# A change to a kernel

A Trainium2 kernel in Tile for eight cores. Each change is traced through the code before it is run; then its result is given, and at the end why.

## The inputs

From the reference program:

~~~python
kernel_name = 'mk_adj_preln_d2_adj_128_7e5ce6'
_drawn_inputs = setup_float32
def setup_float32(seed: int = 0):
    np.random.seed(seed)
    _w = jnp.asarray
    def _rec_inputs():
        import jax
        import jax.numpy as jnp
        _gk = jax.random.key(0)
        x = -0.000929 + 1 * jax.random.normal(jax.random.fold_in(_gk, 1), (3327, 128), jnp.float32)
        _w = (1.0 + jnp.arange(3327, dtype=jnp.float32)) ** -0.5
        _w = _w / _w.mean()
        _pij = jnp.clip(0.00120228 * _w[:, None] * _w[None, :], 0.0, 1.0)
        _a = jax.random.uniform(jax.random.fold_in(_gk, 2), (3327, 3327)) < _pij
        _a = jnp.logical_or(_a, jnp.eye(3327, dtype=bool))
        _af = _a.astype(jnp.float32)
        _af = _af * jax.random.uniform(jax.random.fold_in(_gk, 3), (3327, 3327), jnp.float32, 0.05, 1)
        adj = _af
        return x, adj
    x, adj = _rec_inputs()
    def _L0_gnn_setup():
        import jax, jax.numpy as jnp
        import numpy as np
        N = 8192
        F = 128
        key = jax.random.key(0)
        k1, k2, k3 = jax.random.split(key, 3)
        x = jax.random.normal(k1, (N, F), dtype=jnp.float32)
        adj = jax.random.uniform(k2, (N, N), dtype=jnp.float32)
        limit = float(np.sqrt(6.0 / (F + F)))
        weight = jax.random.uniform(k3, (F, F), dtype=jnp.float32, minval=-limit, maxval=limit)
        return {'x': x, 'adj': adj, 'weight': weight}
    _L0_gnn_all = _L0_gnn_setup()
    _L0_gnn_in = {k: v for k, v in _L0_gnn_all.items() if k in ('weight', )}
    del _L0_gnn_all
    def _L1_gnn_setup():
        import jax, jax.numpy as jnp
        import numpy as np
        N = 1024
        D = 128
        H = 8
        key = jax.random.key(0)
        ks = jax.random.split(key, 7)
        s = (D * H) ** (-0.5)
        return {'x': jax.random.normal(ks[0], (N, D), dtype=jnp.float32), 'spatial_encoding': jax.random.normal(ks[1], (N, N), dtype=jnp.float32), 'edge_encoding': jax.random.normal(ks[2], (N, N), dtype=jnp.float32), 'Wq': jax.random.normal(ks[3], (D * H, D), dtype=jnp.float32) * s, 'Wk': jax.random.normal(ks[4], (D * H, D), dtype=jnp.float32) * s, 'Wv': jax.random.normal(ks[5], (D * H, D), dtype=jnp.float32) * s, 'Wo': jax.random.normal(ks[6], (D, D * H), dtype=jnp.float32) * s}
    _L1_gnn_all = _L1_gnn_setup()
    _L1_gnn_in = {k: v for k, v in _L1_gnn_all.items() if k in ('Wq', 'Wk', 'Wv', 'Wo', )}
    del _L1_gnn_all
    return {
        "x": x,
        "adj": adj,
        "L0_gnn_weight": _L0_gnn_in["weight"],
        "L1_gnn_Wq": _L1_gnn_in["Wq"],
        "L1_gnn_Wk": _L1_gnn_in["Wk"],
        "L1_gnn_Wv": _L1_gnn_in["Wv"],
        "L1_gnn_Wo": _L1_gnn_in["Wo"],
    }
def setup_float32(seed=0):
    import zlib
    import numpy as np
    out = dict(_drawn_inputs(seed))
    spreads = {}
    factors = {'L1_gnn_Wq': 8.0, 'L1_gnn_Wk': 8.0, 'L1_gnn_Wv': 6.345, 'L1_gnn_Wo': 8.0}
    for name, (base, spread) in spreads.items():
        noise = np.random.default_rng([zlib.crc32(name.encode()), seed]).standard_normal(out[name].shape)
        drawn = base * np.exp(spread * noise) if base else spread * noise
        out[name] = jnp.asarray(drawn.astype(out[name].dtype))
    for name, factor in factors.items():
        out[name] = (out[name] * factor).astype(out[name].dtype)
    return out
def setup_inputs():
    return {k: jnp.asarray(v).astype(jnp.bfloat16) for k, v in setup_float32(0).items()}
~~~

## The kernel

This version passes the check below.

~~~python
from contextlib import ExitStack
import concourse.bass as bass
from concourse import mybir
from concourse.masks import make_identity
AF = mybir.ActivationFunctionType
ALU = mybir.AluOpType
AX = mybir.AxisListType
BF = mybir.dt.bfloat16
F32 = mybir.dt.float32
I32 = mybir.dt.int32
ET = mybir.EngineType
PSUM = bass.MemoryType.PSUM
N = 3327
NP = 3328
T = 26
HD = 16
SC = 128.0 ** -0.5
GROUPS = [list(range(8))]
LX = 3568
PIECES = [1, 1, 1, 1, 2, 2, 3, 3, 4, 4, 4]
S_MAX = 40.0
L_LO, L_HI = 1e-10, 1e30
def input_shard_spec():
    return {}
def rows(t):
    return 128 if t < T - 1 else 127
def kernel(tc, ins, outs):
    nc = tc.nc
    x, adj, w0 = ins["x"], ins["adj"], ins["L0_gnn_weight"]
    wq, wk, wv, wo = (ins["L1_gnn_W" + c] for c in "qkvo")
    out = outs[0]
    pid = nc.partition_id()
    row_m = pid * 416
    row_l = nc.s_assert_within(pid * 416 + 415 - (pid + 1) // 8, 0, N - 1)
    row_x = nc.s_assert_within(pid * 416 - (pid + 7) // 8, 0, N - 1)
    starts = [sum(PIECES[:k]) for k in range(len(PIECES))]
    e_dram = [nc.dram_tensor("e_dram%d" % k, [n, 128, NP], BF) for k, n in enumerate(PIECES)]
    def e_of(t):
        k = max(k for k in range(len(PIECES)) if starts[k] <= t)
        return e_dram[k][t - starts[k]]
    ctx = ExitStack()
    with ctx:
        const = ctx.enter_context(tc.tile_pool(name="const", bufs=1))
        ident = const.tile([128, 128], BF, name="ident")
        make_identity(nc, ident[:])
        identf = const.tile([128, 128], F32, name="identf")
        make_identity(nc, identf[:])
        epsc = const.tile([128, 1], F32, name="epsc")
        nc.vector.memset(epsc[:], -0.5)
        hmask = const.tile([128, HD], F32, name="hmask")
        nmask = const.tile([128, 1], F32, name="nmask")
        iz = const.tile([128, 384], BF, name="iz")
        izv = const.tile([128, 272], BF, name="izv")
        izo = const.tile([128, 272], BF, name="izo")
        qT = const.tile([128, LX], BF, name="qT")
        kT = const.tile([128, LX], BF, name="kT")
        gq = const.tile([128, 27, HD, 8], BF, name="gq")
        gk = const.tile([128, 27, HD, 8], BF, name="gk")
        gv = const.tile([128, 8, 417], BF, name="gv")
        wvT = const.tile([128, 8, 128], BF, name="wvT")
        xT = const.tile([128, 417], BF, name="xT")
        vsb = const.tile([128, HD, T, 9], BF, name="vsb")
        wot = const.tile([128, 8, 128], BF, name="wot")
        ohat = const.tile([128, 8, 417], BF, name="ohat")
        oT = const.tile([128, 417], BF, name="oT")
        xx = const.tile([105, 4, 128], F32, name="xx")
        esb = const.tile([128, T, 416], BF, name="esb")
        ex = const.tile([104, 8, 128], BF, name="ex")
        okc = const.tile([128, 12], F32, name="okc")
        ep = ctx.enter_context(tc.tile_pool(name="ep", bufs=4))
        e_tiles = {}
        def load_e(pr, t):
            e = ep.tile([128, NP], BF, name="e")
            nc.sync.dma_start(e[0:rows(t), :], e_of(t)[0:rows(t), :])
            e_tiles[pr, t] = e
        with tc.tile_pool(name="p0", bufs=1) as p0, tc.tile_pool(name="p0w", bufs=2) as p0w, \
                tc.tile_pool(name="ps0", bufs=6, space=PSUM) as ps0, \
                tc.tile_pool(name="ps1", bufs=2, space=PSUM) as ps1, \
                tc.manual_schedule(engines={ET.PE, ET.Activation, ET.DVE, ET.Pool}):
            adjw = p0.tile([105, 4, 4, 832], BF, name="adjw")
            nc.gpsimd.memset(adjw[:, 3, :, 831:832], 0.0)
            xw = p0.tile([105, 4, 128], BF, name="xw")
            for c in range(4):
                n = 832 if c < 3 else 831
                nc.sync.dma_start(adjw[0:103, c, :, 0:n], adj[bass.ds(row_m, 412), 832 * c:832 * c + n].rearrange("(p k) m -> p k m", k=4))
            for c in range(4):
                n, m0 = 832 if c < 3 else 831, 832 * c
                nc.scalar.dma_start(adjw[103:104, c, 0:3, 0:n], adj[bass.ds(row_m + 412, 3), m0:m0 + n].rearrange("(p k) m -> p k m", p=1))
                nc.scalar.dma_start(adjw[103:104, c, 3:4, 0:n], adj[bass.ds(row_l, 1), m0:m0 + n].rearrange("(p k) m -> p k m", p=1))
                nc.gpsimd.dma_start(adjw[104:105, c, :, 0:n], adj[bass.ds(row_x, 1), m0:m0 + n].unsqueeze(1).to_broadcast([1, 4, n]))
            nc.gpsimd.dma_start(xw[103:104, 0:3, :], x[bass.ds(row_m + 412, 3), :].rearrange("(p k) f -> p k f", p=1))
            nc.gpsimd.dma_start(xw[103:104, 3:4, :], x[bass.ds(row_l, 1), :].rearrange("(p k) f -> p k f", p=1))
            nc.gpsimd.dma_start(xw[104:105], x[bass.ds(row_x, 1), :].unsqueeze(1).to_broadcast([1, 4, 128]))
            nc.gpsimd.dma_start(xw[0:103], x[bass.ds(row_m, 412), :].rearrange("(p k) f -> p k f", k=4))
            wn = {}
            for nm, w in (("q", wq), ("k", wk), ("v", wv)):
                wn[nm] = p0.tile([128, 8, 128], BF, name="wn" + nm)
                nc.sync.dma_start(wn[nm][:], w[:, :].rearrange("(b p) f -> p b f", p=128))
            w0s = p0.tile([128, 128], BF, name="w0s")
            nc.sync.dma_start(w0s[:], w0[:, :])
            won = p0.tile([128, 128, 8], BF, name="won")
            nc.sync.dma_start(won[:], wo[:, :].rearrange("c (j h) -> c j h", h=8))
            nc.gpsimd.memset(iz[:], 0.0)
            nc.gpsimd.tensor_copy(iz[:, 128:256], ident[:])
            nc.gpsimd.tensor_copy(izv[:], iz[:, bass.ds(112 - 16 * pid, 272)])
            nc.gpsimd.tensor_copy(izo[:], iz[:, bass.ds(16 * pid, 272)])
            nc.gpsimd.memset(ex[96:104, :, :], 0.0)
            nc.gpsimd.memset(vsb[:, :, :, 8:9], 1.0)
            spin = p0.tile([128, 512], BF, name="spin")
            nc.vector.memset(spin[:], 1.0)
            pw = ps1.tile([128, 512], F32, name="pw", tag="a")
            for k in range(11):
                nc.tensor.matmul(pw[:], lhsT=spin[:, 0:128], rhs=spin[:], start=True, stop=True)
            nc.vector.tensor_reduce(hmask[:], identf[:].rearrange("p (i h) -> p i h", h=8), AX.X, ALU.add)
            nc.vector.tensor_scalar(nmask[:], identf[:, 127:128], -1.0, 1.0, ALU.mult, ALU.add)
            def pool_rsqrt(dst, src):
                nc.gpsimd.tensor_tensor(dst, src, epsc[0:105, :].to_broadcast([105, 4]), ALU.pow)
            def ln_stats(src):
                st = p0w.tile([105, 4, 6], F32, name="st")
                mv = p0w.tile([105, 4, 2], F32, name="mv")
                rs = p0w.tile([105, 4], F32, name="rs")
                for k in range(4):
                    nc.vector.bn_stats(st[:, k, :], src[:, k, :])
                for k in range(4):
                    nc.vector.bn_aggr(mv[:, k, :], st[:, k, :])
                nc.vector.tensor_scalar_add(mv[:, :, 1], mv[:, :, 1], 1e-5)
                pool_rsqrt(rs[:], mv[:, :, 1])
                return mv, rs
            def ln_apply(dst, src, mv, rs):
                for k in range(4):
                    nc.vector.tensor_scalar(dst[:, k, :], src[:, k, :], mv[:, k, 0:1], rs[:, k:k + 1], ALU.subtract, ALU.mult)
            dgp = p0.tile([105, 4, 4], F32, name="dgp")
            junk = p0.tile([105, 832], BF, name="junk")
            adjT = p0.tile([104, 32, 420], BF, name="adjT")
            pas = {}
            def degree(c):
                nc.vector.tensor_reduce(dgp[:, 0:2, c], adjw[:, c, 0:2, :], AX.X, ALU.add)
                for k in (2, 3):
                    nc.scalar.activation(junk[:], adjw[:, c, k, :], AF.Copy, accum_out=dgp[:, k, c:c + 1])
            def turn(v):
                pa = ps0.tile([104, 2, 4, 106], BF, name="pa", tag="tr")
                for u in (2 * v, 2 * v + 1):
                    for k in range(4):
                        nc.tensor.transpose(pa[:, u - 2 * v, k, 0:105], adjw[:, u // 8, k, 416 * (u // 4 % 2) + u % 4:416 * (u // 4 % 2) + 416:4], ident[0:105, 0:105])
                pas[v] = pa
            def keep(v, act=False):
                cp = nc.scalar.copy if act else nc.vector.tensor_copy
                cp(adjT[:, 2 * v:2 * v + 2, :].rearrange("m u (k p) -> m u k p", k=4), pas[v][:, :, :, 0:105])
            def expand(t2):
                pe = ps0.tile([128, 2, 4, 104], BF, name="pe", tag="tr")
                for t in (t2, t2 + 1):
                    for k in range(4):
                        a = 0
                        while a < 128:
                            c, o = divmod(128 * t + a, 832)
                            n = min(128 - a, 832 - o)
                            nc.tensor.transpose(pe[a:a + n, t - t2, k, :], adjw[0:104, c, k, o:o + n], ident[0:104, 0:104])
                            a += n
                nc.scalar.activation(esb[:, t2:t2 + 2, :].rearrange("m t (p k) -> m t k p", k=4), pe[:], AF.Exp, scale=2.0)
            def send(k0, k1):
                with tc.collective(replica_groups=GROUPS, shared_outs=[e_dram[k][:, :, :] for k in range(k0, k1)], sems=k1 - k0) as cc:
                    incs = []
                    for kk in range(k0, k1 + 1):
                        if kk < k1:
                            incs.append(sum(cc.remote_dma_broadcast_einops(
                                e_dram[kk][t].rearrange("p (r n) -> p r n", r=8), esb[:, starts[kk] + t, :],
                                remote_sem=cc.sems[kk - k0], repeat="R p n -> S p R n") for t in range(PIECES[kk])))
                        if kk > k0:
                            cc.wait_inc(cc.sems[kk - 1 - k0], incs[kk - 1 - k0], acquire=[e_dram[kk - 1][:, :, :]])
            hw = p0.tile([105, 4, 128], BF, name="hw")
            mv, rs = ln_stats(xw)
            degree(0)
            for v in range(4):
                turn(v)
            keep(0)
            keep(1, True)
            ln_apply(hw, xw, mv, rs)
            degree(1)
            for v in range(4, 8):
                turn(v)
            keep(4, True)
            degree(2)
            keep(2)
            keep(3)
            keep(7, True)
            for v in range(8, 12):
                turn(v)
            degree(3)
            dinw = p0.tile([105, 4], F32, name="dinw")
            nc.vector.tensor_reduce(dinw[:], dgp[:], AX.X, ALU.add)
            nc.vector.tensor_scalar_add(dinw[:], dinw[:], 1.0 + 1e-8)
            pool_rsqrt(dinw[:], dinw[:])
            keep(5)
            keep(6)
            keep(9, True)
            keep(11, True)
            for v in range(12, 16):
                turn(v)
            hsw = p0.tile([105, 4, 128], BF, name="hsw")
            for k in range(4):
                nc.vector.tensor_scalar(hsw[:, k, :], hw[:, k, :], 0.0, dinw[:, k:k + 1], ALU.max, ALU.mult)
            hsa = p0.tile([104, 8, 512], BF, name="hsa")
            with tc.collective(replica_groups=GROUPS, shared_outs=[hsa[:]], sems=1) as cc:
                (recv,) = cc.sems
                inc = cc.remote_dma_broadcast_einops(hsa[:], hsw[0:104].rearrange("p k f -> p (k f)"), remote_sem=recv, repeat="R p f -> S p R f")
                cc.wait_inc(recv, inc, acquire=[hsa[:]])
            for v in (8, 10, 12, 14):
                keep(v)
            for v in (13, 15):
                keep(v, True)
            for t2 in range(0, 2, 2):
                expand(t2)
            send(0, 2)
            wT = {}
            for nm in "qkv":
                pz = ps0.tile([128, 8, 128], BF, name="pz", tag="tr")
                for b in range(8):
                    nc.tensor.transpose(pz[:, b, :], wn[nm][:, b, :], ident[:])
                wT[nm] = wvT if nm == "v" else p0.tile([128, 8, 128], BF, name="wT" + nm)
                nc.vector.tensor_copy(wT[nm][:], pz[:].rearrange("f b q -> f (b q)").rearrange("f (j h) -> f h j", h=8))
            pz = ps0.tile([128, 8, 128], BF, name="pz", tag="tr")
            for h in range(8):
                nc.tensor.transpose(pz[:, h, :], won[:, :, h], ident[:])
            nc.vector.tensor_copy(wot[:], pz[:])
            for t2 in range(2, 10, 2):
                expand(t2)
            pag = ps1.tile([128, 420], F32, name="pag", tag="a")
            for k in range(4):
                nc.tensor.matmul(pag[:, 105 * k:105 * k + 105], lhsT=hsw[:, k, :], rhs=ident[0:105, 0:105],
                                 start=(k == 0), stop=False, skip_group_check=True)
            for u in range(32):
                nc.tensor.matmul(pag[:], lhsT=hsa[:, u // 4, 128 * (u % 4):128 * (u % 4) + 128], rhs=adjT[:, u, :], start=False, stop=(u == 31), skip_group_check=True)
            agT = p0.tile([128, 420], BF, name="agT")
            nc.vector.tensor_copy(agT[:], pag[:])
            po = ps1.tile([105, 4, 128], F32, name="po", tag="a")
            for k in range(4):
                nc.tensor.matmul(po[:, k, :], lhsT=agT[:, 105 * k:105 * k + 105], rhs=w0s[:], start=True, stop=True)
            for k in range(4):
                nc.scalar.activation(xx[:, k, :], po[:, k, :], AF.Relu, scale=dinw[:, k:k + 1])
            for k in range(4):
                nc.vector.tensor_add(xx[:, k, :], xx[:, k, :], xw[:, k, :])
            h2 = p0.tile([105, 4, 128], BF, name="h2")
            mv, rs = ln_stats(xx)
            ln_apply(h2, xx, mv, rs)
            for t2 in range(10, T, 2):
                expand(t2)
            for t in range(2):
                load_e(0, t)
            send(2, len(PIECES))
            ph = ps1.tile([128, 4, 106], BF, name="ph", tag="a")
            for k in range(4):
                nc.tensor.transpose(ph[:, k, 0:105], h2[:, k, :], ident[0:105, 0:105])
            nc.vector.tensor_scalar_max(xT[:, 1:417].rearrange("f (p k) -> f k p", k=4), ph[:, :, 0:104], 0.0)
            nc.vector.tensor_scalar_max(xT[:, 0:1], ph[:, 0, 104:105], 0.0)
            def project(nm, g, acts):
                pl = ps1.tile([128, 8, HD], F32, name="pl", tag="a")
                for h in range(8):
                    pg = ps0.tile([128, 417], F32, name="pg", tag="tr")
                    nc.tensor.matmul(pg[:], lhsT=wT[nm][:, h, :], rhs=xT[:], start=True, stop=True)
                    cp = nc.scalar.copy if h in acts else nc.vector.tensor_copy
                    cp(g[:, 0:26, :, h].rearrange("j t i -> j i t"), pg[:, 0:416].rearrange("j (i t) -> j i t", i=HD))
                for h in range(8):
                    nc.tensor.matmul(pl[:, h, :], lhsT=wT[nm][:, h, :], rhs=xT[:, 26:417:26], start=True, stop=True)
                nc.vector.tensor_copy(g[:, 26, :, :].rearrange("j i h -> j h i"), pl[:])
            def lay(g, dst, cp):
                for t0 in range(0, 27, 8):
                    n = min(8, 27 - t0)
                    pt = ps0.tile([128, 8, 128], BF, name="pt", tag="tr")
                    for t in range(n):
                        nc.tensor.transpose(pt[:, t, :], g[:, t0 + t, :, :].rearrange("j i h -> j (i h)"), ident[:])
                    cp(dst[:, bass.ds(16 * pid + 128 * t0, 128 * n)], pt[:, 0:n, :].rearrange("p t n -> p (t n)"))
            project("k", gk, (1, 3, 5, 7))
            project("q", gq, (1, 3))
            lay(gk, kT, nc.scalar.copy)
            lay(gq, qT, nc.vector.tensor_copy)
        NU = 13
        with tc.tile_pool(name="kp", bufs=4) as kp, \
                tc.tile_pool(name="pp", bufs=8) as pp, tc.tile_pool(name="rp", bufs=2) as rp, \
                tc.tile_pool(name="pss", bufs=2, space=PSUM) as pss, \
                tc.tile_pool(name="psa", bufs=1, space=PSUM) as psa, \
                tc.manual_schedule(engines={ET.PE, ET.Activation, ET.DVE}):
            units = [(h, c) for c in range(6) for h in range(2)] + [None]
            total = T * NU
            LAG = 3
            NG = (total + 2) // 3
            state = {}
            def emit_qk(pr, g):
                kz = state["kz", pr]
                us = [(u // NU, u % NU) for u in range(3 * g, min(3 * g + 3, total))]
                s = pss.tile([128, 3, 512], F32, name="s")
                for j, (t, u) in enumerate(us):
                    for h in range(2):
                        i = 2 * pr + h
                        lo = 128 - i
                        lhsT = kz[h][:, lo + 128 * t:lo + 128 * t + 128]
                        if units[u] is None:
                            nc.tensor.matmul(s[:, j, 256 * h:256 * h + 256], lhsT=lhsT, rhs=qT[:, lo + 3072:lo + 3328],
                                             start=(h == 0), stop=True, skip_group_check=True)
                        elif units[u][0] == h:
                            c = units[u][1]
                            nc.tensor.matmul(s[:, j, :], lhsT=lhsT, rhs=qT[:, lo + 512 * c:lo + 512 * c + 512], start=True, stop=True)
                p = pp.tile([128, 3, 512], BF, name="p")
                nc.scalar.activation(p[:, 0:len(us), :], s[:, 0:len(us), :], AF.Exp, scale=SC)
                return us, p
            def emit_mul(pr, us, p):
                j = 0
                while j < len(us):
                    t, u = us[j]
                    m = rows(t)
                    if (pr, t) not in e_tiles:
                        load_e(pr, t)
                    e = e_tiles[pr, t]
                    if units[u] is None:
                        pv = p[0:m, j, :].rearrange("p (h n) -> p h n", h=2)
                        nc.vector.tensor_mul(pv, pv, e[0:m, 3072:3328].unsqueeze(1).to_broadcast([m, 2, 256]))
                        j += 1
                    else:
                        h, c = units[u]
                        n = 2 if h == 0 and j + 1 < len(us) else 1
                        if n == 2:
                            nc.vector.tensor_mul(p[0:m, j:j + 2, :], p[0:m, j:j + 2, :],
                                                 e[0:m, 512 * c:512 * c + 512].unsqueeze(1).to_broadcast([m, 2, 512]))
                        else:
                            nc.vector.tensor_mul(p[0:m, j, :], p[0:m, j, :], e[0:m, 512 * c:512 * c + 512])
                        j += n
            def emit_av(pr, us, p):
                if ("acc", pr) not in state:
                    state["acc", pr] = psa.tile([128, 2, T, 9], F32, name="acc", tag="acc")
                acc = state["acc", pr]
                for j, (t, u) in enumerate(us):
                    m = rows(t)
                    if units[u] is None:
                        subs = [(h, 24 + b, 256 * h + 128 * b) for h in range(2) for b in range(2)]
                    else:
                        subs = [(units[u][0], 4 * units[u][1] + b, 128 * b) for b in range(4)]
                    for h, tn, off in subs:
                        nc.tensor.matmul(acc[:, h, tn, :], lhsT=p[0:m, j, off:off + 128], rhs=vsb[0:m, 2 * pr + h, t, :],
                                         start=(t == 0 and u == 0 and off == 0), stop=(t == T - 1), skip_group_check=True)
            def value(h):
                pg = psa.tile([128, 417], F32, name="pgv", tag="misc" if h % 2 else "acc")
                nc.tensor.matmul(pg[:], lhsT=wvT[:, h, :], rhs=xT[:], start=True, stop=True)
                nc.vector.tensor_copy(gv[:, h, :], pg[:])
            def rotate_v(i):
                pv = psa.tile([128, 8, T], F32, name="pv", tag="misc")
                nc.tensor.matmul(pv[:], lhsT=izv[:, 144 - i:272 - i], rhs=gv[:, :, 26 * i:26 * i + 26], start=True, stop=False)
                nc.tensor.matmul(pv[:], lhsT=izv[:, 16 - i:144 - i], rhs=gv[:, :, 26 * i + 1:26 * i + 27], start=False, stop=True)
                nc.vector.tensor_copy(vsb[:, i, :, 0:8].rearrange("p t h -> p h t"), pv[:])
            def mask_k(pr, a, b):
                for h in range(2):
                    lo = 128 - 2 * pr - h
                    nc.vector.tensor_scalar_mul(state["kz", pr][h][:, lo + a:lo + b], kT[:, lo + a:lo + b],
                                                hmask[:, 2 * pr + h:2 * pr + h + 1])
            def make_k(pr):
                state["kz", pr] = [kp.tile([128, LX], BF, name="kz") for h in range(2)]
            def take(pr):
                acc = state["acc", pr]
                if pr < HD // 2 - 1:
                    a = rp.tile([128, 2, T, 9], F32, name="a")
                    nc.vector.tensor_copy(a[:], acc[:])
                    state["acc", pr] = a
            def finish(pr):
                acc = state["acc", pr]
                rl = rp.tile([128, 2, T], F32, name="rl")
                nc.vector.reciprocal(rl[:], acc[:, :, :, 8])
                nc.vector.tensor_mul(rl[:, :, T - 1], rl[:, :, T - 1], nmask[:].to_broadcast([128, 2]))
                ob = rp.tile([128, 2, 8, T], BF, name="ob")
                for h in range(2):
                    nc.vector.tensor_mul(ob[:, h].rearrange("p h t -> p t h"), acc[:, h, :, 0:8],
                                         rl[:, h, :].unsqueeze(2).to_broadcast([128, T, 8]))
                state["ob", pr] = ob
            def unrotate(pr):
                ob = state["ob", pr]
                pr_t = psa.tile([128, 8, 53], F32, name="prot", tag="misc")
                for h in range(2):
                    i = 2 * pr + h
                    nc.tensor.matmul(pr_t[:, :, 26 * h:26 * h + 26], lhsT=izo[:, i:i + 128], rhs=ob[:, h],
                                     start=(h == 0), stop=False, skip_group_check=True)
                    nc.tensor.matmul(pr_t[:, :, 26 * h + 1:26 * h + 27], lhsT=izo[:, 128 + i:256 + i], rhs=ob[:, h],
                                     start=False, stop=True, skip_group_check=True)
                w = 52 * pr
                if pr == 0:
                    nc.vector.tensor_copy(ohat[:, :, 0:53], pr_t[:])
                else:
                    nc.vector.tensor_copy(ohat[:, :, w + 1:w + 53], pr_t[:, :, 1:53])
                    nc.vector.tensor_add(ohat[:, :, w], ohat[:, :, w], pr_t[:, :, 0])
            def out_proj(pr):
                a, b = 52 * pr, 52 * pr + (52 if pr < HD // 2 - 1 else 53)
                pj = psa.tile([128, 53], F32, name="pj", tag="misc")
                for h in range(8):
                    nc.tensor.matmul(pj[:, 0:b - a], lhsT=wot[:, h, :], rhs=ohat[:, h, a:b], start=(h == 0), stop=(h == 7))
                nc.vector.tensor_copy(oT[:, a:b], pj[:, 0:b - a])
            pend = []
            for pr in range(HD // 2):
                if pr == 0:
                    make_k(0)
                    mask_k(0, 0, 512)
                for g in range(NG):
                    us, p = emit_qk(pr, g)
                    pend.append((pr, g, us, p))
                    if pr == 0 and 1 <= g < 5:
                        for h in (2 * g - 2, 2 * g - 1):
                            value(h)
                    if pr == 0 and g == 5:
                        rotate_v(0)
                        rotate_v(1)
                    lag = LAG if pr else max(LAG, min(6, 11 - g // 2))
                    while len(pend) > lag or (pend[0][0] < pr and g >= 1):
                        a = pend.pop(0)
                        emit_av(a[0], a[2], a[3])
                        if a[1] == NG - 1:
                            take(a[0])
                    emit_mul(pr, us, p)
                    if pr > 0 and g == 3:
                        finish(pr - 1)
                    if pr == 0 and g in (6, 7, 8):
                        mask_k(0, 512 + 1024 * (g - 6), min(NP, 1536 + 1024 * (g - 6)))
                    if pr == 0 and g >= 14 and g % 6 == 2 and 2 + (g - 14) // 6 < HD:
                        rotate_v(2 + (g - 14) // 6)
                    if pr < HD // 2 - 1 and g == 79:
                        make_k(pr + 1)
                    if pr < HD // 2 - 1 and g >= 80 and g % 4 == 0 and g < 80 + 4 * 4:
                        mask_k(pr + 1, 208 * (g - 80), 208 * (g - 80) + 832)
                    if pr > 0 and g == 12:
                        unrotate(pr - 1)
                    if pr > 0 and g == 18:
                        out_proj(pr - 1)
            for a in pend:
                emit_av(a[0], a[2], a[3])
            finish(HD // 2 - 1)
            unrotate(HD // 2 - 1)
            out_proj(HD // 2 - 1)
        with tc.tile_pool(name="p2", bufs=1) as p2, tc.tile_pool(name="ps2", bufs=1, space=PSUM) as ps2:
            pf = ps2.tile([104, 4, 128], BF, name="pf")
            pe = ps2.tile([1, 128], BF, name="pe")
            for k in range(4):
                nc.tensor.transpose(pf[:, k, :], oT[:, 1 + k:417:4], ident[:])
            nc.tensor.transpose(pe[:], oT[:, 0:1], ident[:])
            fin = p2.tile([104, 512], BF, name="fin")
            nc.vector.tensor_add(fin[:], pf[:].rearrange("p k c -> p (k c)"), xx[0:104].rearrange("p k c -> p (k c)"))
            exl = p2.tile([1, 128], BF, name="exl")
            nc.vector.tensor_copy(exl[:], pe[:])
            every = p2.tile([104, 8, 512], BF, name="every")
            with tc.collective(replica_groups=GROUPS, shared_outs=[every[:], ex[103:104, :, :]], sems=1) as cc:
                (recv,) = cc.sems
                inc = cc.remote_dma_broadcast_einops(every[:], fin[:], remote_sem=recv, repeat="R p f -> S p R f")
                inc += cc.remote_dma_broadcast_einops(ex[103:104, :, :], exl[:], remote_sem=recv, repeat="R p f -> S p R f")
                cc.wait_inc(recv, inc, acquire=[every[:], ex[103:104, :, :]])
            nc.vector.tensor_add(every[96:104, 0:7, 384:512], every[96:104, 0:7, 384:512], ex[96:104, 1:8, :])
            late = out[0:2912, :].rearrange("(r p k) f -> p r (k f)", p=104, k=4)
            nc.sync.dma_start(late[0:96], every[0:96, 0:7, :])
            nc.sync.dma_start(late[96:104], every[96:104, 0:7, :])
            nc.scalar.dma_start(out[2912:3324, :].rearrange("(p k) f -> p (k f)", k=4), every[0:103, 7, :])
            nc.scalar.dma_start(out[3324:N, :].rearrange("(p k) f -> p (k f)", p=1), every[103:104, 7, 0:384])
~~~

## The check

Each version is built for the chip and then run in the instruction-level simulator with its race detector on. The run must end, and the outputs must be finite and agree with the reference within bounds. A version can fail by a data race, a semaphore race, a deadlock, NaN or inf, wrong values, a read of memory that it has not written, or a refusal by the build. The simulator fills memory that was never written with NaN and refuses most reads of bytes that still belong to an earlier tile. Tile gives a tile its slot at its first write; tiles of one tag take their slots in the order in which the code first writes them, while other ready work may be reordered; a deadlock over slots is found when the kernel is built.

## Change 1, to the kernel above

~~~diff
--- before.py
+++ after.py
@@ -75,23 +75,20 @@
             e_tiles[pr, t] = e
         with tc.tile_pool(name="p0", bufs=1) as p0, tc.tile_pool(name="p0w", bufs=2) as p0w, \
                 tc.tile_pool(name="ps0", bufs=6, space=PSUM) as ps0, \
-                tc.tile_pool(name="ps1", bufs=2, space=PSUM) as ps1, \
+                tc.tile_pool(name="ps1", bufs=1, space=PSUM) as ps1, \
                 tc.manual_schedule(engines={ET.PE, ET.Activation, ET.DVE, ET.Pool}):
-            adjw = p0.tile([105, 4, 4, 832], BF, name="adjw")
-            nc.gpsimd.memset(adjw[:, 3, :, 831:832], 0.0)
+            adjw = p0.tile([105, 4, NP], BF, name="adjw")
+            nc.gpsimd.memset(adjw[:, :, N:NP], 0.0)
             xw = p0.tile([105, 4, 128], BF, name="xw")
-            for c in range(4):
-                n = 832 if c < 3 else 831
-                nc.sync.dma_start(adjw[0:103, c, :, 0:n], adj[bass.ds(row_m, 412), 832 * c:832 * c + n].rearrange("(p k) m -> p k m", k=4))
-            for c in range(4):
-                n, m0 = 832 if c < 3 else 831, 832 * c
-                nc.scalar.dma_start(adjw[103:104, c, 0:3, 0:n], adj[bass.ds(row_m + 412, 3), m0:m0 + n].rearrange("(p k) m -> p k m", p=1))
-                nc.scalar.dma_start(adjw[103:104, c, 3:4, 0:n], adj[bass.ds(row_l, 1), m0:m0 + n].rearrange("(p k) m -> p k m", p=1))
-                nc.gpsimd.dma_start(adjw[104:105, c, :, 0:n], adj[bass.ds(row_x, 1), m0:m0 + n].unsqueeze(1).to_broadcast([1, 4, n]))
+            for k in range(4):
+                nc.sync.dma_start(adjw[0:103, k, 0:N], adj[bass.ds(row_m, 412), :].rearrange("(p k) m -> p k m", k=4)[:, k, :])
+            nc.scalar.dma_start(adjw[103:104, 0:3, 0:N], adj[bass.ds(row_m + 412, 3), :].rearrange("(p k) m -> p k m", p=1))
+            nc.scalar.dma_start(adjw[103:104, 3:4, 0:N], adj[bass.ds(row_l, 1), :].rearrange("(p k) m -> p k m", p=1))
+            nc.gpsimd.dma_start(adjw[104:105, :, 0:N], adj[bass.ds(row_x, 1), :].unsqueeze(1).to_broadcast([1, 4, N]))
+            nc.scalar.dma_start(xw[0:103], x[bass.ds(row_m, 412), :].rearrange("(p k) f -> p k f", k=4))
             nc.gpsimd.dma_start(xw[103:104, 0:3, :], x[bass.ds(row_m + 412, 3), :].rearrange("(p k) f -> p k f", p=1))
             nc.gpsimd.dma_start(xw[103:104, 3:4, :], x[bass.ds(row_l, 1), :].rearrange("(p k) f -> p k f", p=1))
             nc.gpsimd.dma_start(xw[104:105], x[bass.ds(row_x, 1), :].unsqueeze(1).to_broadcast([1, 4, 128]))
-            nc.gpsimd.dma_start(xw[0:103], x[bass.ds(row_m, 412), :].rearrange("(p k) f -> p k f", k=4))
             wn = {}
             for nm, w in (("q", wq), ("k", wk), ("v", wv)):
                 wn[nm] = p0.tile([128, 8, 128], BF, name="wn" + nm)
@@ -108,9 +105,11 @@
             nc.gpsimd.memset(vsb[:, :, :, 8:9], 1.0)
             spin = p0.tile([128, 512], BF, name="spin")
             nc.vector.memset(spin[:], 1.0)
-            pw = ps1.tile([128, 512], F32, name="pw", tag="a")
-            for k in range(11):
-                nc.tensor.matmul(pw[:], lhsT=spin[:, 0:128], rhs=spin[:], start=True, stop=True)
+            pw = ps1.tile([128, 512], F32, name="pw", tag="w")
+            def warm(n):
+                for k in range(n):
+                    nc.tensor.matmul(pw[:], lhsT=spin[:, 0:128], rhs=spin[:], start=True, stop=True)
+            warm(11)
             nc.vector.tensor_reduce(hmask[:], identf[:].rearrange("p (i h) -> p i h", h=8), AX.X, ALU.add)
             nc.vector.tensor_scalar(nmask[:], identf[:, 127:128], -1.0, 1.0, ALU.mult, ALU.add)
             def pool_rsqrt(dst, src):
@@ -129,33 +128,28 @@
             def ln_apply(dst, src, mv, rs):
                 for k in range(4):
                     nc.vector.tensor_scalar(dst[:, k, :], src[:, k, :], mv[:, k, 0:1], rs[:, k:k + 1], ALU.subtract, ALU.mult)
-            dgp = p0.tile([105, 4, 4], F32, name="dgp")
-            junk = p0.tile([105, 832], BF, name="junk")
+            CD = 1472
+            dgp = p0.tile([105, 2, 4], F32, name="dgp")
+            junk = p0.tile([105, NP - CD], BF, name="junk")
             adjT = p0.tile([104, 32, 420], BF, name="adjT")
             pas = {}
-            def degree(c):
-                nc.vector.tensor_reduce(dgp[:, 0:2, c], adjw[:, c, 0:2, :], AX.X, ALU.add)
-                for k in (2, 3):
-                    nc.scalar.activation(junk[:], adjw[:, c, k, :], AF.Copy, accum_out=dgp[:, k, c:c + 1])
-            def turn(v):
-                pa = ps0.tile([104, 2, 4, 106], BF, name="pa", tag="tr")
-                for u in (2 * v, 2 * v + 1):
-                    for k in range(4):
-                        nc.tensor.transpose(pa[:, u - 2 * v, k, 0:105], adjw[:, u // 8, k, 416 * (u // 4 % 2) + u % 4:416 * (u // 4 % 2) + 416:4], ident[0:105, 0:105])
-                pas[v] = pa
-            def keep(v, act=False):
+            def degree(k):
+                nc.vector.tensor_reduce(dgp[:, 0, k:k + 1], adjw[:, k, 0:CD], AX.X, ALU.add)
+                nc.scalar.activation(junk[:], adjw[:, k, CD:NP], AF.Copy, accum_out=dgp[:, 1, k:k + 1])
+            def turn(k, v):
+                pa = ps0.tile([104, 8, 106], BF, name="pa", tag="tr")
+                for u in range(8):
+                    R, j = 2 * v + u // 4, u % 4
+                    nc.tensor.transpose(pa[:, u, 0:105], adjw[:, k, 416 * R + j:416 * R + 416:4], ident[0:105, 0:105])
+                pas[k, v] = pa
+            def keep(k, v, act=False):
                 cp = nc.scalar.copy if act else nc.vector.tensor_copy
-                cp(adjT[:, 2 * v:2 * v + 2, :].rearrange("m u (k p) -> m u k p", k=4), pas[v][:, :, :, 0:105])
+                cp(adjT[:, 8 * v:8 * v + 8, 105 * k:105 * k + 105], pas[k, v][:, :, 0:105])
             def expand(t2):
                 pe = ps0.tile([128, 2, 4, 104], BF, name="pe", tag="tr")
                 for t in (t2, t2 + 1):
                     for k in range(4):
-                        a = 0
-                        while a < 128:
-                            c, o = divmod(128 * t + a, 832)
-                            n = min(128 - a, 832 - o)
-                            nc.tensor.transpose(pe[a:a + n, t - t2, k, :], adjw[0:104, c, k, o:o + n], ident[0:104, 0:104])
-                            a += n
+                        nc.tensor.transpose(pe[:, t - t2, k, :], adjw[0:104, k, 128 * t:128 * t + 128], ident[0:104, 0:104])
                 nc.scalar.activation(esb[:, t2:t2 + 2, :].rearrange("m t (p k) -> m t k p", k=4), pe[:], AF.Exp, scale=2.0)
             def send(k0, k1):
                 with tc.collective(replica_groups=GROUPS, shared_outs=[e_dram[k][:, :, :] for k in range(k0, k1)], sems=k1 - k0) as cc:
@@ -167,47 +161,33 @@
                                 remote_sem=cc.sems[kk - k0], repeat="R p n -> S p R n") for t in range(PIECES[kk])))
                         if kk > k0:
                             cc.wait_inc(cc.sems[kk - 1 - k0], incs[kk - 1 - k0], acquire=[e_dram[kk - 1][:, :, :]])
+            def degree_scale():
+                nc.vector.tensor_add(dinw[:], dgp[:, 0, :], dgp[:, 1, :])
+                nc.vector.tensor_scalar_add(dinw[:], dinw[:], 1.0 + 1e-8)
+                pool_rsqrt(dinw[:], dinw[:])
             hw = p0.tile([105, 4, 128], BF, name="hw")
-            mv, rs = ln_stats(xw)
-            degree(0)
-            for v in range(4):
-                turn(v)
-            keep(0)
-            keep(1, True)
-            ln_apply(hw, xw, mv, rs)
-            degree(1)
-            for v in range(4, 8):
-                turn(v)
-            keep(4, True)
-            degree(2)
-            keep(2)
-            keep(3)
-            keep(7, True)
-            for v in range(8, 12):
-                turn(v)
-            degree(3)
+            hsw = p0.tile([105, 4, 128], BF, name="hsw")
             dinw = p0.tile([105, 4], F32, name="dinw")
-            nc.vector.tensor_reduce(dinw[:], dgp[:], AX.X, ALU.add)
-            nc.vector.tensor_scalar_add(dinw[:], dinw[:], 1.0 + 1e-8)
-            pool_rsqrt(dinw[:], dinw[:])
-            keep(5)
-            keep(6)
-            keep(9, True)
-            keep(11, True)
-            for v in range(12, 16):
-                turn(v)
-            hsw = p0.tile([105, 4, 128], BF, name="hsw")
-            for k in range(4):
-                nc.vector.tensor_scalar(hsw[:, k, :], hw[:, k, :], 0.0, dinw[:, k:k + 1], ALU.max, ALU.mult)
+            for k in range(4):
+                degree(k)
+                if k == 1:
+                    mv, rs = ln_stats(xw)
+                if k == 3:
+                    degree_scale()
+                for v in range(4):
+                    turn(k, v)
+                if k == 2:
+                    ln_apply(hw, xw, mv, rs)
+                for v in range(4):
+                    if (k, v) == (3, 2):
+                        for i in range(4):
+                            nc.vector.tensor_scalar(hsw[:, i, :], hw[:, i, :], 0.0, dinw[:, i:i + 1], ALU.max, ALU.mult)
+                    keep(k, v, v == 1 or (v == 3 and k >= 1))
             hsa = p0.tile([104, 8, 512], BF, name="hsa")
             with tc.collective(replica_groups=GROUPS, shared_outs=[hsa[:]], sems=1) as cc:
                 (recv,) = cc.sems
                 inc = cc.remote_dma_broadcast_einops(hsa[:], hsw[0:104].rearrange("p k f -> p (k f)"), remote_sem=recv, repeat="R p f -> S p R f")
                 cc.wait_inc(recv, inc, acquire=[hsa[:]])
-            for v in (8, 10, 12, 14):
-                keep(v)
-            for v in (13, 15):
-                keep(v, True)
             for t2 in range(0, 2, 2):
                 expand(t2)
             send(0, 2)
@@ -247,6 +227,7 @@
             for t in range(2):
                 load_e(0, t)
             send(2, len(PIECES))
+            warm(3)
             ph = ps1.tile([128, 4, 106], BF, name="ph", tag="a")
             for k in range(4):
                 nc.tensor.transpose(ph[:, k, 0:105], h2[:, k, :], ident[0:105, 0:105])
@@ -269,13 +250,14 @@
                     for t in range(n):
                         nc.tensor.transpose(pt[:, t, :], g[:, t0 + t, :, :].rearrange("j i h -> j (i h)"), ident[:])
                     cp(dst[:, bass.ds(16 * pid + 128 * t0, 128 * n)], pt[:, 0:n, :].rearrange("p t n -> p (t n)"))
+            warm(4)
             project("k", gk, (1, 3, 5, 7))
-            project("q", gq, (1, 3))
+            project("q", gq, (1, 3, 5))
             lay(gk, kT, nc.scalar.copy)
             lay(gq, qT, nc.vector.tensor_copy)
         NU = 13
         with tc.tile_pool(name="kp", bufs=4) as kp, \
-                tc.tile_pool(name="pp", bufs=8) as pp, tc.tile_pool(name="rp", bufs=2) as rp, \
+                tc.tile_pool(name="pp", bufs=11) as pp, tc.tile_pool(name="rp", bufs=2) as rp, \
                 tc.tile_pool(name="pss", bufs=2, space=PSUM) as pss, \
                 tc.tile_pool(name="psa", bufs=1, space=PSUM) as psa, \
                 tc.manual_schedule(engines={ET.PE, ET.Activation, ET.DVE}):
@@ -397,13 +379,11 @@
                 for g in range(NG):
                     us, p = emit_qk(pr, g)
                     pend.append((pr, g, us, p))
-                    if pr == 0 and 1 <= g < 5:
-                        for h in (2 * g - 2, 2 * g - 1):
-                            value(h)
-                    if pr == 0 and g == 5:
-                        rotate_v(0)
-                        rotate_v(1)
-                    lag = LAG if pr else max(LAG, min(6, 11 - g // 2))
+                    if pr == 0 and g < 8:
+                        value(g)
+                    if pr == 0 and g in (8, 9):
+                        rotate_v(g - 8)
+                    lag = LAG if pr else max(LAG, min(9, 14 - g // 2))
                     while len(pend) > lag or (pend[0][0] < pr and g >= 1):
                         a = pend.pop(0)
                         emit_av(a[0], a[2], a[3])
@@ -412,10 +392,10 @@
                     emit_mul(pr, us, p)
                     if pr > 0 and g == 3:
                         finish(pr - 1)
-                    if pr == 0 and g in (6, 7, 8):
-                        mask_k(0, 512 + 1024 * (g - 6), min(NP, 1536 + 1024 * (g - 6)))
-                    if pr == 0 and g >= 14 and g % 6 == 2 and 2 + (g - 14) // 6 < HD:
-                        rotate_v(2 + (g - 14) // 6)
+                    if pr == 0 and g in (10, 12, 14):
+                        mask_k(0, 512 * g - 4608, min(NP, 512 * g - 3584))
+                    if pr == 0 and g >= 20 and g % 4 == 0 and 2 + (g - 20) // 4 < HD:
+                        rotate_v(2 + (g - 20) // 4)
                     if pr < HD // 2 - 1 and g == 79:
                         make_k(pr + 1)
                     if pr < HD // 2 - 1 and g >= 80 and g % 4 == 0 and g < 80 + 4 * 4:
~~~

### Trace

**Step 1. The hunks in order.**
- `ps1` goes from `bufs=2` to `bufs=1`. `adjw` becomes `[105, 4, NP]`, indexed row-slot then column; its memset and DMAs are rewritten, and the `xw[0:103]` load moves to the scalar queue.
- `pw` takes its own tag `"w"`, and `warm(n)` wraps the dummy matmuls.
- `dgp` becomes `[105, 2, 4]` and `junk` `[105, 1856]`. `degree`, `turn`, `keep` and `expand` are re-indexed by `k`.
- `degree_scale` is new, and one loop over `k` replaces the hand order. All keeps now precede the `hsa` collective.
- `warm(3)` and `warm(4)` are added, `project("q")` gives head 5 to ScalarE, and `pp` goes from 8 to 11.
- Phase two: `value(g)` for g < 8, `rotate_v` at 8 and 9, a lag up to 9, masks at 10, 12, 14, and later rotations at 20, 24 and so on.

**Step 2. Is every byte of `adjw` written before it is read?** Rows 0..102: `adj[bass.ds(row_m, 412), :]` viewed as 103 × 4 × 3327, slot k taken, gives [103, 3327] into `adjw[0:103, k, 0:N]`. Row 103 gets slots 0..2 from `row_m + 412` (largest row 2912 + 414 = 3326, inside 3327) and slot 3 from `row_l`. Row 104 is `row_x` broadcast to [1, 4, 3327]. The memset covers column 3327 in all four slots and all 105 rows. No byte is left out, and the memset is disjoint from the DMAs. Each contiguous run is 6654 bytes, so descriptors number a few per row, far from 65,535. The moved `xw` load still covers 0..102. These loads are plain copies, legal on their queues.

**Step 3. Do the new transposes name the same columns?** `turn(k, v)` reads `416 * R + j` in steps of 4, with R = 2v + u//4 and j = u % 4. For v=0, u=0: columns 0, 4, …, 412, which is 104. For v=1, u=5: R=3, j=1, from 1249. For v=3, u=7: R=7, j=3, 2915 … 3327, the last being the zeroed column. The destination index 8v + u satisfies (8v+u)//4 = R and (8v+u)%4 = j, matching `hsa[:, u // 4, 128 * (u % 4):…]` in the aggregation. `keep` writes `105 * k:105 * k + 105`, the same k-major layout that `pag` uses. All 16 (k, v) pairs fill 32 × 420.

**Step 4. Does the odd count of 105 damage a neighbour in PSUM?** The Trainium skill's PSUM page says a 2-byte transpose writes pairs, and an odd count zeroes the half-word after the last element. `pa` is `[104, 8, 106]`: each u starts at 212u bytes, a multiple of 4, and the zero falls in column 105, which `[:, :, 0:105]` skips. Size 8 × 212 = 1696 bytes, within one bank.

**Step 5. `expand`.** `adjw[0:104, k, 128 * t:128 * t + 128]` at t=0 is 0..127, at t=12 is 1536..1663, at t=25 is 3200..3327. The output is a [128, 104] block of `pe`, starting at 208-byte multiples; 104 is even. The old split loop existed only for the 832 boundaries, and none remain.

**Step 6. Degree.** DVE sums 0..1471 into `dgp[:, 0, k]`, ScalarE sums 1472..3327 (1856 elements, exactly `junk`'s width) into `dgp[:, 1, k]`. `degree_scale` adds [105, 4] to [105, 4]. It names `dinw`, bound before its first call at k=3, after `degree(3)`. The total is the old row sum, regrouped.

**Step 7. The loop's order on each engine.** At k=1 `ln_stats` gives `mv, rs`, at k=2 `ln_apply` fills `hw`, at k=3 `dinw` is made, and before `keep(3, 2)` `hsw` is written. Every reader follows its writer. Tag `tr` has six slots: turns (0,0..3), (1,0), (1,1) take them; (1,2) waits for one of their keeps, such as `keep(0, 0)`, which needs only `degree(0)` before it on DVE. `keep(3, 3)` needs only its own transposes. Pool does two short rsqrt calls, both before the collective. No cycle appears, and the `hsa` collective's sems and count are unchanged.

**Step 8. Can one slot of tag `a` lock?** First writes: `pag`, `po`, `ph`, `pl` (k), `pl` (q). `po` needs `agT`, which is the read that ends `pag`. `ph` needs `h2`, derived from `xx`, whose activations end `po`. `pl` needs `xT`, which ends `ph`. The second `pl` waits for the DVE copy of the first, which precedes the q copies on DVE; the q `pg` matmuls come earlier on PE and depend on nothing later. Tags `w`, `a` and six `tr` slots make 8 banks. Only matmuls touch `pw`, from an initialised `spin`, so its bank sees one engine.

**Step 9. SBUF.** Phase one: const, with padding, 83,328 bytes; `ep` 26,624; `p0` about 84,000; `p0w` 320; total about 194,300. Phase two: 83,328 + 26,624 + `kp` 28,544 + `pp` 33,792 + `rp` 5,888 = 178,176. The limit is about 212,992, so both fit with more than 18,000 bytes to spare.

**Step 10. Does the accumulator meet `value` in tag `acc`?** The line is `lag = LAG if pr else max(LAG, min(9, 14 - g // 2))`; the larger lag belongs to pair 0. At g=0..8 `pend` holds at most 9, so nothing is popped. At g=9 it holds 10 and `emit_av` of g=0 first writes `acc`. `value(0, 2, 4, 6)` use tag `acc` at g ≤ 6 and are copied by DVE before `emit_mul` of the same g. So the slot order is 0, 2, 4, 6, `acc`, and no `value` follows the long-lived tile. `misc` holds values 1, 3, 5, 7, then the rotations.

**Step 11. Are `vsb` slices written before the first read?** `rotate_v(0)` at g=8 comes after all eight `value` calls; `rotate_v(1)` at g=9 stands above the `while`, so it precedes the first `emit_av`, which reads slices 0 and 1. Later: g=20 gives 2, g=44 gives 8, g=72 gives 15, and g=76 would give 16 and is stopped. NG is (338 + 2)//3 = 113, so all 16 exist before pair 1 reads slices 2 and 3.

**Step 12. Masks of `kz`.** g=10: 512..1536. g=12: 1536..2560. g=14: 2560..min(3328, 3584). First need of t=4 is unit 52, in g=17 (units 51..53), after all three. Up to g=16 only t ≤ 3 is read, covered by `mask_k(0, 0, 512)`.

**Step 13. `p` slots.** At g=9 ten tiles live; g=10 takes the eleventh; g=11 waits for `emit_av` of g=0, already earlier on PE, which needs `emit_mul` of g=0, earlier on DVE. At g=30 the lag is 3. At the pair change the `pend[0][0] < pr and g >= 1` test drains as before, so `take` precedes `finish` at g=3.

**Step 14. Weighing.** No fault was found. The riskiest access is the first write of `acc` after the `value` tiles sharing its slot; `len(pend) > lag` with lag 9 holds it until g=9, after `value(7)` and both rotations. The other delicate item, the transposed `adjT` layout, agrees index by index with its reader. The forecast is that the version passes.

Verdict before the run: it passes the check (chance of passing: 92 in 100).

### Result

The version passed the check.

## Why change 1 passed

A near version read memory that it had not written, or went out of bounds:

~~~text
concourse.bass_interp.WorkerFailure: Worker process crashed during simulation: 2 (exit code 1), 3 (exit code 1), 4 (exit code 1), 5 (exit code 1), 6 (exit code 1), 7 (exit code 1), 8 (exit code 1)
Worker 2 raised RuntimeError: Attempt to read data for sbuf tensor kz_906 (id: 55) accessed memory that's potentially conflicting with
- adjw_195 (line 80, id: 28)
(The other workers' errors are in this exception's `raised`, and on stderr.)
~~~

From that version to this one:

~~~diff
--- before.py
+++ after.py
@@ -394,5 +394,5 @@
                         finish(pr - 1)
                     if pr == 0 and g in (10, 12, 14):
-                        mask_k(0, 512 * g // 2 - 2048, min(NP, 512 * g // 2 - 1024))
+                        mask_k(0, 512 * g - 4608, min(NP, 512 * g - 3584))
                     if pr == 0 and g >= 20 and g % 4 == 0 and 2 + (g - 20) // 4 < HD:
                         rotate_v(2 + (g - 20) // 4)
~~~

The easiest place to break was the span that `mask_k` writes into the pair-0 `kz` tiles. `emit_qk` reads `kz[h][:, lo + 128 * t:lo + 128 * t + 128]`, reaching relative column 3328 at t=25. `mask_k(0, 0, 512)` covers 0..512; `mask_k(0, 512 * g - 4608, min(NP, 512 * g - 3584))` at g = 10, 12, 14 covers 512..1536, 1536..2560 and 2560..3328, so no column is left out. Each call also precedes its need: g=16 still reads only t=3, and t=4 begins at unit 52, in g=17.

The near version wrote `512 * g // 2 - 2048`, giving 512..1536, 1024..2048 and 1536..2560. Columns 2560..3328 were never written. The first such read is t=20, unit 260, in g=86. Its message names a read of `kz_906` meeting `adjw_195`: `kz` takes space that `adjw` held in the closed pool `p0`, and the unwritten columns still carry those bytes. The message does not print the columns, so t=20 is the likely first read.

The rule, from the check and the message, is that most reads of bytes that still belong to an earlier tile are refused.

On a chip. No chip run of this version is shown, and a pass in the simulator leaves that open.

The trace in hindsight. Step 12 decided it: its three mask ranges are contiguous up to 3328 and finish before g=17. The result also agrees with step 10's order for the `acc` slot and with step 9's finding that both phases fit, in the build and the simulator only; it does not check the byte totals themselves.

Step 7 is false at "which needs only `degree(0)` before it on DVE": the `spin` memset and the `hmask` and `nmask` operations also stand earlier on DVE, none waiting on a `tr` slot, so no cycle follows. The other steps recount correctly.

To carry over. When a masked copy is spread over loop trips, evaluate the start and end at every trip, check that the ranges join up to the last column read, and check that each precedes its first read.
